# A change to a kernel

A Trainium2 kernel in raw Bass. Each change is traced through the code before it is run; then its result is given, and at the end why.

## The inputs

From the reference program:

~~~python
kernel_name = 'mk_decoder_preln_d1_seqx_r4_25f238'
~~~

The reference program's inputs, by name, type and shape:

~~~text
x: float32 [16, 128, 512]
ctx_2048: float32 [16, 128, 512]
mask_BxS2_bk0: bool [16, 128]
L0_attn_Wq: float32 [512, 512]
L0_attn_bq: float32 [512]
L0_attn_Wk: float32 [512, 512]
L0_attn_bk: float32 [512]
L0_attn_Wv: float32 [512, 512]
L0_attn_bv: float32 [512]
L0_attn_Wo: float32 [512, 512]
L0_attn_bo: float32 [512]
L0_attn_alibi_slopes: float32 [16]
L0_ffn_gate_w: float32 [512, 1536]
L0_ffn_up_w: float32 [512, 1536]
L0_ffn_down_w: float32 [1536, 512]
L0_ffn_gate_scale: float32 [1536]
L0_ffn_up_scale: float32 [1536]
L0_ffn_down_scale: float32 [512]
~~~

## The kernel

This version passes the check below. Parts that the changes do not touch are left out, as marked.

~~~python
from contextlib import ExitStack
import concourse.bass as bass
from concourse import mybir
B, S, D, H, F = 16, 128, 512, 16, 1536
HD = D // H
P = 128
KT = D // P
GT = 4
G = B // GT
TG = GT * S
HG = H // 4
FT = F // P
EPS = 1e-5
CAP = 30.0
X_SCALE = float(D) ** -0.5
NEG = 1e30
UNBOUNDED = 3e38
EXPONENT_BITS = 0x7F800000
MIN_NORMAL = 2.0 ** -6
ROUNDER = 1.5 * 2.0 ** 20
TO_NAN = 3.4028234663852886e38 / 464.0
ALU = mybir.AluOpType
ACT = mybir.ActivationFunctionType
AX = mybir.AxisListType
# ... lines 25 to 45 left out
def before_slot(g, k):
    if is_now(g, G - 1) and k // 2 + 1 == HG:
        return []
    return [("QK"[k % 2], k // 2 + 1)]
def after_slot(k):
    return [("N", i) for i in range(GT)] if k == 2 * HG - 3 else []
def is_now(g, n):
    return isinstance(g, int) and g == n
def slot_items(g, k):
    if is_now(g, 0):
        return []
    return [(n, k - lag) for n, lag in (("RO", 4), ("PT", 3), ("XS", 2), ("T2", 1)) if 0 <= k - lag < GT]
FIRST_USES = len(attention_order(0))
LOOP_USES = len(attention_order(1))
NPB = 4
NSB = 2
BEFORE_WO = 2
NORM_AT = 9
LAST_USES = len(attention_order(G - 1))
assert LOOP_USES % NPB == 0 and 2 * FT % 8 == 0 and 2 * FT % (8 - NPB) == 0
Q_BUFS = 3
SLABS = 3 * HG
HEAD_SLABS = SLABS // 3
SLABS_AT = [range(HEAD_SLABS + k, HEAD_SLABS + k + 1) if k < SLABS - HEAD_SLABS else () for k in range(2 * HG)]
def build(nc, x, memT, mem, mask, wT, bq, bk, bv, bo, slopes, gate_w, up_w, down_w, gate_s, up_s, down_s, out):
    quantized = nc.dram_tensor("quantized", [FT, 3, P, 512], F32).ap()
    with ExitStack() as ctx:
        def sb(name, shape, dt, where=ctx):
            return where.enter_context(nc.sbuf_tensor(name, shape, dt))
        def sem(name):
            return ctx.enter_context(nc.semaphore(name))
        bank = [ctx.enter_context(nc.psum_tensor(f"bank{n}", [P, 512], F32)) for n in range(8)]
# ... lines 78 to 85 left out
        minus_half = sb("minus_half", [P, GT], F32)
        gate_c = sb("gate_c", [P, FT], F32)
        up_c = sb("up_c", [P, FT], F32)
        half_gate = sb("half_gate", [P, FT], F32)
        fuse_c = sb("fuse_c", [P, FT], F32)
        R_WO, R_XT, R_CT, R_END = 12288, 16384, 20480, 24576
        reduced = sb("reduced", [P, R_END], F32R)
# ... lines 93 to 99 left out
        cT_lo = reduced[:, R_CT + 2048:R_END].rearrange("p (k n) -> p k n", k=KT)
        gu_w = reduced[:, 0:12288].rearrange("p (f w k n) -> p f w k n", f=FT, w=2, k=KT)
        down_q = reduced[:, R_WO:R_WO + 6144].rearrange("p (f n) -> p f n", f=FT)
        FD = (R_XT - R_WO) // 512
        x3 = [(xT_hi, xT_lo)] + [(cT_hi, cT_lo)] * (G - 1)
        att = ExitStack()
        with att:
# ... lines 107 to 110 left out
            alibi = sb("alibi", [P, H, S], F32, att)
            q_w = sb("q_w", [P, Q_BUFS, 512], F32, att)
            q_m = sb("q_m", [P, 2, 512], F32, att)
            q_z = sb("q_z", [P, 512], F32, att)
# ... lines 115 to 135 left out
        with ffn:
            tanh_g = sb("tanh_g", [P, 2, TG], F32, ffn)
            silu2 = sb("silu2", [P, 2, TG], F32, ffn)
            fused = sb("fused", [P, 2, TG], F32, ffn)
            f_parts = sb("f_parts", [P, FT, 2, TG], F32R, ffn)
            f_hi, f_lo = f_parts[:, :, 0], f_parts[:, :, 1]
            y_sb = sb("y_sb", [P, 2, D], F32, ffn)
            down_c = sb("down_c", [P, D], F32, ffn)
        EARLY = 4 * (4 * TG + TG + GT * D + 4 * GT * S + H * S + 512 * (Q_BUFS + 3) + TG + 2 * D)
        LATE_SLICE = (EARLY - 3 * 2 * 4 * TG) // (2 * 4 * TG)
# ... lines 146 to 154 left out
        bn_done, var_ready, eps_added, rstd_ready, xn_ready = (
            sem("bn_done"), sem("var_ready"), sem("eps_added"), sem("rstd_ready"), sem("xn_ready"))
        proj_filled = [sem(f"proj_filled{n}") for n in range(NPB)]
        proj_drained = [sem(f"proj_drained{n}") for n in range(NPB)]
        xT_hi_ready, v_ready, k_ready, q_ready = (
# ... lines 160 to 168 left out
        xs_step, xs_ready, xs_exped, xs_weight, x2_added = (
            sem("xs_step"), sem("xs_ready"), sem("xs_exped"), sem("xs_weight"), sem("x2_added"))
        q_loaded = [sem(f"q_loaded{n}") for n in range(Q_BUFS)]
        q_stored = [sem(f"q_stored{n}") for n in range(Q_BUFS)]
        q_step, q_prepared, q_rounded, q_pool = sem("q_step"), sem("q_prepared"), sem("q_rounded"), sem("q_pool")
        gu_loaded = [sem(f"gu_loaded{n}") for n in range(FT)]
        down_loaded, down_late_loaded, down_c_loaded = sem("down_loaded"), sem("down_late_loaded"), sem("down_c_loaded")
        filled = [sem(f"filled{n}") for n in range(8)]
# ... lines 177 to 180 left out
        y_stored = [sem(f"y_stored{n}") for n in range(2)]
        def proj_use(item, g):
            if isinstance(g, int):
                n = uses_start(g) + attention_order(g).index(item)
                return n % NPB, n // NPB
            n = FIRST_USES + attention_order(1).index(item)
            return n % NPB, n // NPB + (g - 1) * (LOOP_USES // NPB)
        def uses_start(g):
            if g == 0:
                return 0
            return FIRST_USES + (min(g, G - 1) - 1) * LOOP_USES + (LAST_USES if g >= G else 0)
        def uses_before(b_, g):
            return (FIRST_USES + NPB - 1 - b_) // NPB + (g - 1) * (LOOP_USES // NPB)
        PROJ_END = 2 * (uses_start(G) + len(attention_order(G))) // NPB
        def epilogue_slot(f, slot):
            if 1 <= f - 3 < 2 * HG:
                slot(f - 3)
        def ffn_use(item, g):
            name, n = item
# ... lines 200 to 203 left out
                b_, u = n, 4 * (g - 1)
            elif name == "D":
                b_, u = GT + n, 4 * g
            else:
                at = 2 * n + "GU".index(name)
                b_, u = at % 8, 1 + 4 * (g - 1) + at // 8
            return b_, u + (0 if b_ < NPB else 2 * FT // (8 - NPB))
        def t3_use(g, i):
            return ffn_use(("T3", i), g)
        def gu_use(item, g):
            return ffn_use(item, g)
        def token_tile(g, i):
            if isinstance(g, int):
                return x_res[:, g * GT + i, :]
            return x_res[:, bass.ds(g * GT + i, 1), :].rearrange("p a n -> p (a n)")
        def next_group_tile(g, i):
            return token_tile(0 if is_now(g, G - 1) else g + 1, i)
        def wait_apart(e, semaphore, value):
            e.wait_ge(semaphore, value)
            if not isinstance(value, int):
                e.nop(nofuse=True)
        def wait_proj(e, item, g):
            b, n = proj_use(item, g)
            e.wait_ge(proj_filled[b], n + 1)
            return proj_bank[b]
        def proj_sem(item, g):
            return proj_drained[proj_use(item, g)[0]]
        block = ctx.enter_context(nc.Block())
        @block.sync
        def _(sp):
            x_t = x.rearrange("b s d -> s b d")
            for i in range(GT):
                sp.dma_start(x_res[:, i, :], x_t[:, i, :]).then_inc(x_first_loaded[i], 16)
            for m in (2, 0, 1, 3):
                sp.dma_start(raw[m].rearrange("p (k n) -> p k n", k=KT),
                             wT[m].rearrange("(k p) n -> p k n", p=P)).then_inc(raw_loaded[m], 16)
            for dst, src in ((bq_c[:], bq), (bk_c[:], bk), (gate_c[:], gate_s), (up_c[:], up_s),
                             (slope_b[:], slopes.partition_broadcast(P)), (bv_b[:], bv.partition_broadcast(P)),
                             (bo_b[:], bo.partition_broadcast(P)),
                             (mask_u8[:].rearrange("p b s -> p (b s)"), mask.partition_broadcast(P))):
                sp.dma_start(dst, src).then_inc(params_loaded, 16)
            sp.wait_ge(w_lo_made, 3)
            sp.dma_start(x_res[:, GT:B, :], x_t[:, GT:B, :]).then_inc(x_rest_loaded, 16)
            def quantize_slab(g, hg, c):
                n = 3 * hg + c
                f = (g - 1) * HG + hg
                src = (gate_w, up_w)[c].rearrange("(k p) (f m) -> f p k m", p=P, m=P) if c < 2 else \
                    down_w.rearrange("(f p) n -> f p n", p=P)
                dst = q_w[:, n % Q_BUFS, :]
                if n >= Q_BUFS:
                    wait_apart(sp, q_stored[n % Q_BUFS], 16 * (n // Q_BUFS) + (g - 1) * (16 * SLABS // Q_BUFS))
                if c < 2:
                    dst = dst.rearrange("p (k m) -> p k m", k=KT)
                    sp.dma_start(dst, src[bass.ds(f, 1)].rearrange("a p k m -> p (a k) m"))\
                        .then_inc(q_loaded[n % Q_BUFS], 16)
                else:
                    sp.dma_start(dst, src[bass.ds(f, 1)].rearrange("a p n -> p (a n)"))\
                        .then_inc(q_loaded[n % Q_BUFS], 16)
            def store_slab(g, hg, c):
                n = 3 * hg + c
                f = (g - 1) * HG + hg
                wait_apart(sp, q_rounded, n + 1 + (g - 1) * 12)
                sp.dma_start(quantized[bass.ds(f, 1), c].rearrange("a p n -> p (a n)"), q_w[:, n % Q_BUFS, :])\
                    .then_inc(q_stored[n % Q_BUFS], 16)
            def load_memT(g, i):
                b = (g - 1) * GT + i
                n = i % 2
                if i >= 2:
                    bk_, u = proj_use(("XS", i - 2), g)
                    wait_apart(sp, proj_filled[bk_], u + 1)
                sp.dma_start(memT_sb[:, n], memT[bass.ds(b, 1)].rearrange("a (k p) m -> p (a k) m", p=P))\
                    .then_inc(memT_loaded[n], 16)
            def load_mem(g, i):
                b = (g - 1) * GT + i
                n = i % 2
                if i >= 2:
                    bk_, u = proj_use(("RO", i - 2), g)
                    wait_apart(sp, proj_filled[bk_], u + 1)
                sp.dma_start(mem_sb[:, n], mem[bass.ds(b, 1)].rearrange("a m d -> m (a d)"))\
                    .then_inc(mem_loaded[n], 16)
            def iteration(g):
                between = {Q_BUFS - 1: [(load_memT, 0), (load_mem, 0), (load_memT, 1), (load_mem, 1)],
                           8: [(load_memT, 2)], 9: [(load_memT, 3)], 10: [(load_mem, 2)], 11: [(load_mem, 3)]}
                slabs = [(hg, c) for hg in range(HG) for c in range(3)]
                for n, (hg, c) in enumerate(slabs):
                    if n >= Q_BUFS:
                        store_slab(g, *slabs[n - Q_BUFS])
                    quantize_slab(g, hg, c)
                    for load, i in between.get(n, []):
                        load(g, i)
                for slab in slabs[-Q_BUFS:]:
                    store_slab(g, *slab)
                for i in (2, 3):
                    bk_, u = proj_use(("RO", i), g)
                    wait_apart(sp, proj_filled[bk_], u + 1)
                for n in range(Q_BUFS):
                    wait_apart(sp, q_stored[n], g * (16 * SLABS // Q_BUFS))
            with sp.Fori(1, G - 1) as g:
                iteration(g)
            iteration(G - 1)
            for i in range(2):
                load_memT(G, i)
                load_mem(G, i)
            b_, u = proj_use(("K", HG - 1), G - 1)
            sp.wait_ge(proj_filled[b_], u + 1)
            between = {7: [(load_memT, 2), (load_memT, 3)], 10: [(load_mem, 2), (load_mem, 3)]}
            for f in range(FT):
                for load, i in between.get(f, []):
                    load(G, i)
                sp.dma_start(gu_w[:, f].rearrange("p w k n -> p w (k n)").bitcast(F32),
                             quantized[f, 0:2].rearrange("w p n -> p w n")).then_inc(gu_loaded[f], 16)
            b_, u = proj_use(("WO", GT - 1), G)
            sp.wait_ge(proj_filled[b_], u + 1)
            sp.dma_start(down_q[:, 0:FD].bitcast(F32), quantized[0:FD, 2].rearrange("f p n -> p f n"))\
                .then_inc(down_loaded, 16)
            b_, u = gu_use(("U", FT - 1), 0)
            sp.wait_ge(filled[b_], u + 1)
            sp.dma_start(down_q[:, FD:].bitcast(F32), quantized[FD:, 2].rearrange("f p n -> p f n"))\
                .then_inc(down_late_loaded, 16)
            for i in (2, 3):
                b_, u = proj_use(("RO", i), G)
                sp.wait_ge(proj_drained[b_], 2 * (u + 1))
            sp.dma_start(down_c[:], down_s.partition_broadcast(P)).then_inc(down_c_loaded, 16)
            def store_out(g):
                for i in range(GT):
                    wait_apart(sp, y_ready, i + 1 + g * GT)
                    sp.dma_start(out[bass.ds(g * GT + i, 1)].rearrange("a s d -> s (a d)"), y_sb[:, i % 2, :])\
                        .then_inc(y_stored[i % 2], 16)
            with sp.Fori(0, G) as g:
                store_out(g)
            sp.wait_ge(y_stored[0], 16 * B // 2)
            sp.wait_ge(y_stored[1], 16 * B // 2)
        @block.gpsimd
        def _(pool):
            pool.memset(identity[:], 0.0).then_inc(consts_made, 1)
            pool.memset(ones[:], 1.0).then_inc(consts_made, 1)
            pool.memset(minus_half[:], -0.5).then_inc(consts_made, 1)
            pool.iota(rel[:], pattern=[[-1, S]], base=0, channel_multiplier=1,
                      allow_small_or_imprecise_dtypes=True).then_inc(rel_made, 1)
            pool.memset(qbd[:], 0.0).then_inc(qbd_zeroed, 1)
            pool.wait_ge(consts_made, 3)
            pool.affine_select(out=identity[:], in_=identity[:], compare_op=ALU.not_equal, fill=1.0,
                               base=0, pattern=[[-1, P]], channel_multiplier=1).then_inc(identity_made, 1)
            def norm_scale(n):
                wait_apart(pool, var_ready, n * GT + GT)
                pool.tensor_scalar(var_eps[:], mv[:, :, 1], EPS, 1.0, ALU.add, ALU.mult).then_inc(eps_added, 1)
                pool.wait_ge(eps_added, n + 1)
                pool.tensor_tensor(rstd[:], var_eps[:], minus_half[:], ALU.pow).then_inc(rstd_ready, 1)
            def low_part(g, hg):
                m = g * HG + hg
                pool.wait_ge(ctx_hi, m + 1)
                pool.tensor_tensor(cT_lo[:, hg, :], ctxT[:], cT_hi[:, hg, :].bitcast(F32), ALU.subtract)\
                    .then_inc(ctx_lo, 1)
            def causal(g, hg):
                for i in range(GT):
                    wait_apart(pool, exped, (g * HG + hg) * GT + i + 1)
                    pool.affine_select(out=probs[:, i], in_=probs[:, i], compare_op=ALU.is_ge, fill=0.0,
                                       base=0, pattern=[[0, 4], [1, S]], channel_multiplier=-1).then_inc(masked, 1)
            def round_slab(g, n):
                w, m = q_w[:, n % Q_BUFS, :], q_m[:, n % 2, :]
                at = (g - 1) * SLABS + n
                pool.wait_ge(q_prepared, 2 * at + 2)
                pool.tensor_tensor(w, w, m, ALU.add).then_inc(q_pool, 1)
                pool.wait_ge(q_pool, at + 1)
                pool.tensor_tensor(w, w, m, ALU.subtract).then_inc(q_rounded, 1)
            def rounds(g, slabs):
                if not is_now(g, 0):
                    for n in slabs:
                        round_slab(g, n)
            def add_bo(g, tiles=range(GT)):
                for i in tiles:
                    wait_apart(pool, xn_ready, (GT if is_now(g, 0) else 2 * g * GT))
                    pool.tensor_tensor(token_tile(g, i), token_tile(g, i), bo_b[:], ALU.add).then_inc(bo_added, 1)
            def heads(g):
                for hg in range(HG):
                    if is_now(g, 0) and hg == 1:
                        add_bo(0)
                    causal(g, hg)
                    if hg > 0:
                        low_part(g, hg - 1)
                    rounds(g, SLABS_AT[2 * hg])
                    rounds(g, SLABS_AT[2 * hg + 1])
                    if hg == 1:
                        norm_scale(2 * g + 1)
            norm_scale(0)
            pool.wait_ge(params_loaded, 16 * 8)
            heads(0)
            def iteration(g):
                low_part(g - 1, HG - 1)
                rounds(g, (0, 1))
                add_bo(g)
                rounds(g, (2, 3))
                norm_scale(2 * g)
                heads(g)
            with pool.Fori(1, G - 1) as g:
                iteration(g)
            iteration(G - 1)
            low_part(G - 1, HG - 1)
            def ffn_lows(g):
                for f in range(FT):
                    if is_now(g, 0) and f == BEFORE_WO:
                        norm_scale(2 * G)
                    if is_now(g, 0) and f == NORM_AT:
                        norm_scale(2 * G + 1)
                    pool.wait_ge(f_hi_ready, g * FT + f + 1)
                    pool.tensor_tensor(f_lo[:, f, :], fused[:, f % 2, :], f_hi[:, f, :].bitcast(F32),
                                       ALU.subtract).then_inc(f_lo_ready, 1)
            ffn_lows(0)
            with pool.Fori(1, G - 1) as g:
                norm_scale(g + 2 * G + 1)
                ffn_lows(g)
            ffn_lows(G - 1)
        @block.scalar
        def _(act):
            def weight_high(m):
                act.wait_ge(raw_loaded[m], 16)
                dst = w_hi[:, m] if m < 3 else wo_hi
                act.activation(dst.rearrange("p k n -> p (k n)"), raw[m], ACT.Copy).then_inc(w_hi_made, 1)
            def x_high(name, i, g):
                src = wait_proj(act, (name, i), g)
                act.activation(xT_hi[:, :, i * S:(i + 1) * S], src[:].rearrange("p (k s) -> p k s", k=KT),
                               ACT.Copy).then_inc(xT_hi_ready, 1)
            def k_out(g, hg):
                src = wait_proj(act, ("K", hg), g)
                act.activation(kT[:], src[:], ACT.Identity, bias=bk_c[:, hg % HG:hg % HG + 1])\
                    .then_inc(proj_sem(("K", hg), g), 2)
            def q_out(g, hg):
                src = wait_proj(act, ("Q", hg), g)
                if is_now(g, 0) and hg == 0:
                    act.wait_ge(qbd_zeroed, 1)
                    act.wait_ge(params_loaded, 16 * 8)
                for j in range(4):
                    rows = slice(HD * j, HD * (j + 1))
                    ins = act.activation(qbd[rows, j, :], src[rows, :], ACT.Identity, bias=bq_c[rows, hg % HG:hg % HG + 1])
                ins.then_inc(proj_sem(("Q", hg), g), 2)
            def softmax_terms(g, hg):
                def tanh(i):
                    act.wait_ge(biased, (g * HG + hg) * GT + i + 1)
                    act.activation(probs[:, i], probs[:, i], ACT.Tanh, scale=1.0 / (float(HD) ** 0.5 * CAP))\
                        .then_inc(tanhed, 1)
                def exp(i):
                    act.wait_ge(tanhed, (g * HG + hg) * GT + i + 1)
                    act.activation(probs[:, i], probs[:, i], ACT.Exp, scale=CAP).then_inc(exped, 1)
                tanh(0)
                for i in range(1, GT):
                    tanh(i)
                    exp(i - 1)
                exp(GT - 1)
            def context_high(g, hg):
                act.wait_ge(ctx_normed, g * HG + hg + 1)
                act.activation(cT_hi[:, hg, :], ctxT[:], ACT.Copy).then_inc(ctx_hi, 1)
            def slot(g, k):
                for name, i in slot_items(g, k):
                    n = i % 2
                    at = (g - 1) * GT + i
                    if name == "PT":
                        src = wait_proj(act, ("PT", i), g)
                        act.activation(x_pT[:, n, :], src[:, 0:S], ACT.Copy).then_inc(proj_sem(("PT", i), g), 2)
                    if name == "XS":
                        act.wait_ge(xs_ready, at + 1)
                        act.activation(x_sc[:, n, :], x_sc[:, n, :], ACT.Exp, bias=x_bias[:, n:n + 1],
                                       accum_out=x_den[:, n:n + 1]).then_inc(xs_exped, 1)
                    if name == "T2":
                        src = wait_proj(act, ("T2", i), g)
                        act.activation(x2T[:].rearrange("p k s -> p (k s)"), src[:], ACT.Copy)\
                            .then_inc(proj_sem(("T2", i), g), 2)
            def heads(g):
                for hg in range(HG):
                    softmax_terms(g, hg)
                    for k in (2 * hg, 2 * hg + 1):
                        for name, i in before_slot(g, k):
                            (q_out if name == "Q" else k_out)(g, i)
                        if k % 2 == 0 and hg > 0:
                            context_high(g, hg - 1)
                        slot(g, k)
                        for name, i in after_slot(k):
                            x_high(name, i, g)
            weight_high(2)
            for i in range(GT):
                x_high("T1", i, 0)
            for m in (0, 1, 3):
                weight_high(m)
            q_out(0, 0)
            k_out(0, 0)
            heads(0)
            with act.Fori(1, G - 1) as g:
                context_high(g - 1, HG - 1)
                heads(g)
            context_high(G - 2, HG - 1)
            heads(G - 1)
            context_high(G - 1, HG - 1)
            def x3_high(g):
                for i in range(GT):
                    bk_, u = t3_use(g, i)
                    act.wait_ge(filled[bk_], u + 1)
                    act.activation(cT_hi[:, :, i * S:(i + 1) * S], bank[bk_][:].rearrange("p (k s) -> p k s", k=KT),
                                   ACT.Copy).then_inc(x3_hi_ready, 1)
            def high(g, f):
                bk_, u = gu_use(("U", f), g)
                act.wait_ge(drained[bk_], 2 * (u + 1))
                if is_now(g, 0) and f == LATE_SLICE:
                    for b_ in range(NPB):
                        act.wait_ge(proj_drained[b_], PROJ_END)
                act.activation(f_hi[:, f, :], fused[:, f % 2, :], ACT.Copy).then_inc(f_hi_ready, 1)
            def gates(g):
                for f in range(FT):
                    bk_, u = gu_use(("G", f), g)
                    act.wait_ge(filled[bk_], u + 1)
                    act.activation(tanh_g[:, f % 2, :], bank[bk_][:], ACT.Tanh, scale=half_gate[:, f:f + 1])\
                        .then_inc(tanh_ready, 1)
                    if f >= 1:
                        high(g, f - 1)
                    if is_now(g, 0):
                        epilogue_slot(f, lambda k: slot(G, k))
                high(g, FT - 1)
            act.wait_ge(fuse_c_made, 3)
            gates(0)
            x3_high(1)
            with act.Fori(1, G - 1) as g:
                gates(g)
                x3_high(g + 1)
            gates(G - 1)
        @block.vector
        def _(dve):
            def norm_stats(n, i, tile):
                dve.bn_stats(bn[:, i, :], tile).then_inc(bn_done, 1)
            def norm_moments(n):
                for i in range(GT):
                    wait_apart(dve, bn_done, n * GT + i + 1)
                    dve.bn_aggr(mv[:, i, :], bn[:, i, :]).then_inc(var_ready, 1)
            def norm_apply(n, tile):
                dve.wait_ge(rstd_ready, n + 1)
                for i in range(GT):
                    dve.tensor_scalar(xn[:, i, :], tile(i), mv[:, i, 0:1], rstd[:, i:i + 1], ALU.subtract,
                                      ALU.mult).then_inc(xn_ready, 1)
            def norm(n, tile):
                for i in range(GT):
                    norm_stats(n, i, tile(i))
                norm_moments(n)
                norm_apply(n, tile)
            def x_low(name, i, g):
                b_, u = proj_use((name, i), g)
                dve.wait_ge(xT_hi_ready, GT * (g + (name == "N")) + i + 1)
                dve.tensor_tensor(xT_lo[:, :, i * S:(i + 1) * S], proj_bank[b_][:].rearrange("p (k s) -> p k s", k=KT),
                                  xT_hi[:, :, i * S:(i + 1) * S].bitcast(F32), ALU.subtract)\
                    .then_inc(proj_drained[b_], 2)
            def v_out(g, tiles=range(GT)):
                for i in tiles:
                    src = wait_proj(dve, ("V", i), g)
                    dve.tensor_tensor(v[:, i, :], src[:], bv_b[:], ALU.add).then_inc(proj_sem(("V", i), g), 2)
            def wo_out(g, tiles=range(GT)):
                for i in tiles:
                    src = wait_proj(dve, ("WO", i), g)
                    t = token_tile(g - 1, i)
                    dve.wait_ge(bo_added, (g - 1) * GT + i + 1)
                    dve.tensor_tensor(t, src[:], t, ALU.add).then_inc(proj_sem(("WO", i), g), 2)
                    b_, u = proj_use(("WO", i), g)
                    wait_apart(dve, proj_drained[b_], 2 * (u + 1))
                    if i < GT - 1 or is_now(g, G):
                        norm_stats(2 * g, i, t)
            def alibi_add(g, hg):
                m = g * HG + hg
                for i in range(GT):
                    dve.wait_ge(scores_filled, m * GT + i + 1)
                    dve.tensor_tensor(probs[:, i].rearrange("p j s -> p (j s)"), score_bank[i % NSB][:],
                                      alibi[:, 4 * hg:4 * hg + 4].rearrange("p j s -> p (j s)"), ALU.add)\
                        .then_inc(biased, 1)
            def normalize_context(g, hg):
                m = g * HG + hg
                dve.wait_ge(ctx_filled, m + 1)
                if not (is_now(g, 0) and hg == 0):
                    dve.wait_ge(ctx_lo, m)
                dve.reciprocal(ctxT[:], den_bank[:]).then_inc(recip_done, 1)
                dve.wait_ge(recip_done, m + 1)
                dve.tensor_tensor(ctxT[:], ctx_bank[:], ctxT[:], ALU.mult).then_inc(ctx_normed, 1)
            def masks(g):
                at = g - 1
                dve.tensor_copy(mask_cap[:], mask_u8[:, bass.ds(at * GT, GT), :]).then_inc(mask_step, 1)
                dve.wait_ge(mask_step, 1 + at)
                dve.tensor_reduce(valid[:], mask_cap[:], AX.X, ALU.max).then_inc(mask_ready, 1)
                wait_apart(dve, mask_ready, 2 * at + 1)
                dve.tensor_scalar(mask_cap[:], mask_cap[:], UNBOUNDED, -NEG, ALU.mult, ALU.add).then_inc(mask_ready, 1)
            def slot(g, k):
                for name, i in slot_items(g, k):
                    n = i % 2
                    at = (g - 1) * GT + i
                    if name == "XS":
                        src = wait_proj(dve, ("XS", i), g)
                        dve.wait_ge(mask_ready, 2 * g)
                        dve.scalar_tensor_tensor(x_sc[:, n, :], src[:, 0:S], X_SCALE, mask_cap[:, i, :], ALU.mult,
                                                 ALU.min).then_inc(proj_sem(("XS", i), g), 2)
                        b_, u = proj_use(("XS", i), g)
                        dve.wait_ge(proj_drained[b_], 2 * (u + 1))
                        dve.tensor_reduce(x_bias[:, n:n + 1], x_sc[:, n, :], AX.X, ALU.max, negate=True)\
                            .then_inc(xs_ready, 1)
                    if name == "RO":
                        dve.wait_ge(xs_exped, at + 1)
                        dve.reciprocal(x_rec[:, n:n + 1], x_den[:, n:n + 1]).then_inc(xs_weight, 1)
                        dve.wait_ge(xs_weight, 2 * at + 1)
                        dve.tensor_tensor(x_w[:, n:n + 1], x_rec[:, n:n + 1], valid[:, i:i + 1], ALU.mult)\
                            .then_inc(xs_weight, 1)
                        dve.wait_ge(xs_weight, 2 * at + 2)
                        src = wait_proj(dve, ("RO", i), g)
                        t = token_tile(g - 1, i)
                        dve.scalar_tensor_tensor(t, src[:], x_w[:, n:n + 1], t, ALU.mult, ALU.add)\
                            .then_inc(proj_sem(("RO", i), g), 2)
            def prepare_slab(g, n):
                at = (g - 1) * SLABS + n
                w, m, z = q_w[:, n % Q_BUFS, :], q_m[:, n % 2, :], q_z[:]
                dve.wait_ge(q_loaded[n % Q_BUFS], 16 * (n // Q_BUFS + 1) + (g - 1) * (16 * SLABS // Q_BUFS))
                if n > 0:
                    dve.wait_ge(q_prepared, 2 * at)
# ... lines 616 to 622 left out
                dve.tensor_tensor(w, w, z, ALU.add).then_inc(q_prepared, 1)
            def prepares(g, slabs):
                if not is_now(g, 0):
                    for n in slabs:
                        prepare_slab(g, n)
            def heads(g):
                def next_tile(i):
                    return next_group_tile(g, i)
                for hg in range(HG):
                    alibi_add(g, hg)
                    if hg > 0:
                        normalize_context(g, hg - 1)
                    elif not is_now(g, 0):
                        norm_stats(2 * g, GT - 1, token_tile(g - 1, GT - 1))
                        norm_moments(2 * g)
                        norm_apply(2 * g, lambda i: token_tile(g - 1, i))
                    for k in (2 * hg, 2 * hg + 1):
                        slot(g, k)
                        prepares(g, SLABS_AT[k])
                        if k == 3:
# ... lines 643 to 647 left out
                        if k == GT:
                            if not is_now(g, 0):
                                wait_proj(dve, ("T2", GT - 1), g)
                            norm_apply(2 * g + 1, next_tile)
# ... lines 652 to 658 left out
            def weight_low(n, m):
                dve.wait_ge(w_hi_made, n + 1)
                hi, lo = (w_hi[:, m], w_lo[:, m]) if m < 3 else (wo_hi, wo_lo)
                dve.tensor_tensor(lo.rearrange("p k n -> p (k n)"), raw[m],
                                  hi.rearrange("p k n -> p (k n)").bitcast(F32), ALU.subtract)\
                    .then_inc(w_lo_made, 1)
# ... lines 665 to 683 left out
            def iteration(g):
                normalize_context(g - 1, HG - 1)
                v_out(g, (0, 1))
                prepares(g, (0,))
                v_out(g, (2,))
                prepares(g, (1,))
                v_out(g, (3,))
                prepares(g, (2,))
                masks(g)
                wo_out(g, (0, 1))
                prepares(g, (3,))
                wo_out(g, (2, 3))
                heads(g)
# ... lines 697 to 701 left out
            def x3_low(g):
                for i in range(GT):
                    bk_, u = t3_use(g, i)
                    dve.wait_ge(x3_hi_ready, (g - 1) * GT + i + 1)
                    dve.tensor_tensor(cT_lo[:, :, i * S:(i + 1) * S], bank[bk_][:].rearrange("p (k s) -> p k s", k=KT),
                                      cT_hi[:, :, i * S:(i + 1) * S].bitcast(F32), ALU.subtract)\
                        .then_inc(drained[bk_], 2)
            def fuse(g, slices=range(FT)):
                for f in slices:
                    at = g * FT + f
                    bg, ug = gu_use(("G", f), g)
                    bu, uu = gu_use(("U", f), g)
# ... lines 714 to 722 left out
                    if is_now(g, 0):
                        if f == BEFORE_WO:
                            norm_apply(2 * G, lambda i: token_tile(G - 1, i))
                        epilogue_slot(f, lambda k: slot(G, k))
                        if f == NORM_AT - 1:
                            for i in range(GT):
# ... lines 729 to 733 left out
            def y_out(g):
                dve.wait_ge(down_c_loaded, 16)
                for i in range(GT):
# ... lines 737 to 739 left out
                    if i >= 2:
                        dve.wait_ge(y_stored[i % 2], 16 * (i // 2) + g * 32)
                    elif not is_now(g, 0):
                        dve.wait_ge(y_stored[i % 2], g * 32)
                    dve.tensor_tensor(y_sb[:, i % 2, :], bank[bk_][:], down_c[:], ALU.mult).then_inc(drained[bk_], 2)
# ... lines 745 to 749 left out
            norm_moments(2 * G)
            fuse(0, range(BEFORE_WO, FT))
            x3_low(1)
            y_out(0)
# ... lines 754 to 761 left out
        def _(pe):
            def take(item, g):
                b_, u = proj_use(item, g)
                if not (is_now(g, 0) and u == 0):
                    pe.wait_ge(proj_drained[b_], 2 * u)
                return proj_bank[b_], proj_filled[b_]
            def transposes(dst, n, i):
                pe.wait_ge(xn_ready, n * GT + i + 1)
                for k in range(KT):
                    ins = pe.transpose(dst[:, k * S:(k + 1) * S], xn[:, i, k * P:(k + 1) * P], identity[:])
                return ins
            def t1(name, i, g, n):
                dst, done = take((name, i), g)
                transposes(dst, n, i).then_inc(done, 1)
            def products(dst, pairs):
                for n, (stationary, moving) in enumerate(pairs):
                    ins = pe.matmul(dst, stationary, moving, start=(n == 0), stop=(n == len(pairs) - 1))
                return ins
            def v_proj(g):
                if is_now(g, 0):
                    for b_ in range(NPB):
                        pe.wait_ge(proj_drained[b_], 2 * GT // NPB)
                for i in range(GT):
                    dst, done = take(("V", i), g)
                    t = slice(i * S, (i + 1) * S)
                    products(dst[:], [p for k in range(KT) for p in (
                        (xT_hi[:, k, t], w_hi[:, 2, k]), (xT_hi[:, k, t], w_lo[:, 2, k]),
                        (xT_lo[:, k, t], w_hi[:, 2, k]))]).then_inc(done, 1)
            def wo_proj(g):
                pe.wait_ge(ctx_lo, g * HG)
                for i in range(GT):
                    dst, done = take(("WO", i), g)
                    t = slice(i * S, (i + 1) * S)
                    products(dst[:], [p for k in range(KT) for p in (
                        (cT_hi[:, k, t], wo_hi[:, k]), (cT_hi[:, k, t], wo_lo[:, k]),
                        (cT_lo[:, k, t], wo_hi[:, k]))]).then_inc(done, 1)
            def qk_proj(g, name, hg):
                m = "QK".index(name)
                dst, done = take((name, hg), g)
                n = slice(hg % HG * P, (hg % HG + 1) * P)
                products(dst[:], [p for k in range(KT) for p in (
                    (w_hi[:, m, k, n], xT_hi[:, k]), (w_hi[:, m, k, n], xT_lo[:, k]),
                    (w_lo[:, m, k, n], xT_hi[:, k]))]).then_inc(done, 1)
            def scores(g, hg):
                m = g * HG + hg
                if hg == 0 and not is_now(g, 0):
                    for b_ in range(NPB):
                        pe.wait_ge(proj_drained[b_], 2 * uses_before(b_, g))
                else:
                    for name in ("Q", "K"):
                        b_, u = proj_use((name, hg), g)
                        pe.wait_ge(proj_drained[b_], 2 * (u + 1))
                for i in range(GT):
                    t = slice(i * S, (i + 1) * S)
                    if not (is_now(g, 0) and hg == 0 and i < NSB):
                        pe.wait_ge(biased, m * GT - NSB + i + 1)
                    pe.matmul(score_bank[i % NSB][:], kT[:, t], qbd[:, :, t], start=True, stop=True)\
                        .then_inc(scores_filled, 1)
            def context(g, hg):
                m = g * HG + hg
                if not (is_now(g, 0) and hg == 0):
                    pe.wait_ge(ctx_normed, m)
                if hg == 0:
                    b_, u = proj_use(("V", GT - 1), g)
                    pe.wait_ge(proj_drained[b_], 2 * (u + 1))
                    b_, u = proj_use(("V", GT - 2), g)
                    pe.wait_ge(proj_drained[b_], 2 * (u + 1))
                for i in range(GT):
# ... lines 830 to 838 left out
                ins.then_inc(ctx_filled, 1)
            def slot(g, k):
                for name, i in slot_items(g, k):
                    n = i % 2
                    dst, done = take((name, i), g)
                    if name == "T2":
                        transposes(dst, 2 * g, i).then_inc(done, 1)
                    if name == "XS":
                        b_, u = proj_use(("T2", i), g)
                        pe.wait_ge(proj_drained[b_], 2 * (u + 1))
                        pe.wait_ge(memT_loaded[n], 16 * (i // 2 + 1) + (g - 1) * 32)
                        products(dst[:, 0:S], [(x2T[:, k_, :], memT_sb[:, n, k_, :]) for k_ in range(KT)])\
                            .then_inc(done, 1)
                    if name == "PT":
                        pe.wait_ge(xs_exped, (g - 1) * GT + i + 1)
                        pe.transpose(dst[:, 0:S], x_sc[:, n, :], identity[:]).then_inc(done, 1)
                    if name == "RO":
                        b_, u = proj_use(("PT", i), g)
                        pe.wait_ge(proj_drained[b_], 2 * (u + 1))
                        pe.wait_ge(mem_loaded[n], 16 * (i // 2 + 1) + (g - 1) * 32)
                        pe.matmul(dst[:], x_pT[:, n, :], mem_sb[:, n, :], start=True, stop=True).then_inc(done, 1)
            def heads(g):
                for hg in range(HG):
                    scores(g, hg)
                    for k in (2 * hg, 2 * hg + 1):
                        for name, i in before_slot(g, k):
                            if i == HG and name == "Q":
                                for n in range(GT):
                                    b_, u = proj_use(("N", n), g)
                                    pe.wait_ge(proj_drained[b_], 2 * (u + 1))
                            qk_proj(g, name, i)
                        slot(g, k)
                        for name, i in after_slot(k):
                            t1(name, i, g, 2 * g + 1)
# ... lines 873 to 889 left out
            def ffn_take(bk_, u):
                if not (isinstance(u, int) and u == 0):
                    pe.wait_ge(drained[bk_], 2 * u)
                return bank[bk_]
            def t3(g):
                for i in range(GT):
                    bk_, u = t3_use(g, i)
                    dst = ffn_take(bk_, u)
                    transposes(dst, g + 2 * G, i).then_inc(filled[bk_], 1)
            def gate_up(g, slices=range(FT)):
                for i in range(GT if not is_now(g, 0) else 0):
                    bk_, u = t3_use(g, i)
                    pe.wait_ge(drained[bk_], 2 * (u + 1))
                if is_now(g, 0):
                    for i in range(GT):
                        b_, u = proj_use(("N", i), G - 1)
                        pe.wait_ge(proj_drained[b_], 2 * (u + 1))
                for f in slices:
                    pe.wait_ge(gu_loaded[f], 16)
                    if is_now(g, 0) and f == 0:
                        pe.wait_ge(biased, G * HG * GT)
                    if is_now(g, 0) and f == 1:
                        pe.wait_ge(ctx_normed, G * HG)
                    for w, name in ((0, "G"), (1, "U")):
                        bk_, u = gu_use((name, f), g)
                        dst = ffn_take(bk_, u)
                        products(dst[:], [(gu_w[:, f, w, k], part[:, k]) for k in range(KT) for part in x3[g if is_now(g, 0) else 1]])\
                            .then_inc(filled[bk_], 1)
                    if is_now(g, 0):
                        epilogue_slot(f, lambda k: slot(G, k))
            def down(g):
                for i in range(GT):
                    bk_, u = gu_use(("D", i), g)
                    dst = ffn_take(bk_, u)
                    t = slice(i * S, (i + 1) * S)
                    for f in range(FT):
                        if i == 0:
                            pe.wait_ge(f_lo_ready, g * FT + f + 1)
                        if is_now(g, 0) and i == 0 and f in (0, FD):
                            pe.wait_ge(down_loaded if f == 0 else down_late_loaded, 16)
                        for n, part in enumerate((f_hi, f_lo)):
                            ins = pe.matmul(dst[:], part[:, f, t], down_q[:, f], start=(f + n == 0),
                                            stop=(f + n == FT))
                    ins.then_inc(filled[bk_], 1)
            gate_up(0, range(BEFORE_WO))
            wo_proj(G)
            gate_up(0, range(BEFORE_WO, FT))
            for b_ in range(NPB):
                pe.wait_ge(proj_drained[b_], PROJ_END)
# ... lines 939 to 946 left out
def kernel(**inputs):
# ... lines 948 to 951 left out
    def per_partition(vector):
        return np.ascontiguousarray(vector.reshape(-1, P).T)
# ... lines 954 to 967 left out
    args = [nc.dram_tensor(k, v.shape, mybir.dt.from_np(v.dtype), kind="ExternalInput").ap()
            for k, v in arrays.items()]
    out = nc.dram_tensor("out", (B, S, D), F32, kind="ExternalOutput").ap()
# ... lines 971 to 974 left out
~~~

## The check

Each version is built for the chip and then run in the instruction-level simulator with its race detector on. The run must end, and the outputs must be finite and agree with the reference within bounds. A version can fail by a data race, a semaphore race, a deadlock, NaN or inf, wrong values, a read of memory that it has not written, or a refusal by the build. The simulator fills memory that was never written with NaN and refuses most reads of bytes that still belong to an earlier tile.

## Change 1, to the kernel above

~~~diff
--- before.py
+++ after.py
@@ -281,37 +281,51 @@
                     wait_apart(sp, proj_filled[bk_], u + 1)
                 sp.dma_start(mem_sb[:, n], mem[bass.ds(b, 1)].rearrange("a m d -> m (a d)"))\
                     .then_inc(mem_loaded[n], 16)
+            def load_gate_up(f):
+                sp.dma_start(gu_w[:, f].rearrange("p w k n -> p w (k n)").bitcast(F32),
+                             quantized[f, 0:2].rearrange("w p n -> p w n")).then_inc(gu_loaded[f], 16)
+            slabs = [(hg, c) for hg in range(HG) for c in range(3)]
             def iteration(g):
-                between = {Q_BUFS - 1: [(load_memT, 0), (load_mem, 0), (load_memT, 1), (load_mem, 1)],
+                between = {Q_BUFS: [(load_memT, 0), (load_mem, 0), (load_memT, 1), (load_mem, 1)],
                            8: [(load_memT, 2)], 9: [(load_memT, 3)], 10: [(load_mem, 2)], 11: [(load_mem, 3)]}
-                slabs = [(hg, c) for hg in range(HG) for c in range(3)]
-                for n, (hg, c) in enumerate(slabs):
-                    if n >= Q_BUFS:
-                        store_slab(g, *slabs[n - Q_BUFS])
-                    quantize_slab(g, hg, c)
-                    for load, i in between.get(n, []):
+                for n in range(Q_BUFS, SLABS):
+                    for load, i in between.get(n, []) if n == Q_BUFS else []:
                         load(g, i)
-                for slab in slabs[-Q_BUFS:]:
+                    store_slab(g, *slabs[n - Q_BUFS])
+                    quantize_slab(g, *slabs[n])
+                    for load, i in between.get(n, []) if n > Q_BUFS else []:
+                        load(g, i)
+                if is_now(g, G - 1):
+                    b_, u = proj_use(("K", HG - 1), g)
+                    sp.wait_ge(proj_filled[b_], u + 1)
+                done = iter(range(FT - HG) if is_now(g, G - 1) else ())
+                for n, slab in enumerate(slabs[-Q_BUFS:]):
+                    for f in (done if n == Q_BUFS - 1 else [f for f, _ in zip(done, range(3))]):
+                        load_gate_up(f)
                     store_slab(g, *slab)
+                for n in range(Q_BUFS):
+                    wait_apart(sp, q_stored[n], g * (16 * SLABS // Q_BUFS))
+                    if not is_now(g, G - 1):
+                        quantize_slab(g + 1, *slabs[n])
                 for i in (2, 3):
                     bk_, u = proj_use(("RO", i), g)
                     wait_apart(sp, proj_filled[bk_], u + 1)
-                for n in range(Q_BUFS):
-                    wait_apart(sp, q_stored[n], g * (16 * SLABS // Q_BUFS))
+            for slab in slabs[:Q_BUFS]:
+                quantize_slab(1, *slab)
             with sp.Fori(1, G - 1) as g:
                 iteration(g)
             iteration(G - 1)
             for i in range(2):
                 load_memT(G, i)
                 load_mem(G, i)
-            b_, u = proj_use(("K", HG - 1), G - 1)
-            sp.wait_ge(proj_filled[b_], u + 1)
-            between = {7: [(load_memT, 2), (load_memT, 3)], 10: [(load_mem, 2), (load_mem, 3)]}
-            for f in range(FT):
-                for load, i in between.get(f, []):
-                    load(G, i)
-                sp.dma_start(gu_w[:, f].rearrange("p w k n -> p w (k n)").bitcast(F32),
-                             quantized[f, 0:2].rearrange("w p n -> p w n")).then_inc(gu_loaded[f], 16)
+            load_gate_up(FT - 4)
+            load_gate_up(FT - 3)
+            load_memT(G, 2)
+            load_memT(G, 3)
+            load_gate_up(FT - 2)
+            load_gate_up(FT - 1)
+            load_mem(G, 2)
+            load_mem(G, 3)
             b_, u = proj_use(("WO", GT - 1), G)
             sp.wait_ge(proj_filled[b_], u + 1)
             sp.dma_start(down_q[:, 0:FD].bitcast(F32), quantized[0:FD, 2].rearrange("f p n -> p f n"))\
@@ -473,9 +487,9 @@
                     for k in (2 * hg, 2 * hg + 1):
                         for name, i in before_slot(g, k):
                             (q_out if name == "Q" else k_out)(g, i)
+                        slot(g, k)
                         if k % 2 == 0 and hg > 0:
                             context_high(g, hg - 1)
-                        slot(g, k)
                         for name, i in after_slot(k):
                             x_high(name, i, g)
             weight_high(2)
~~~

### Trace

1. The hunks, in order.
- SP gains `load_gate_up(f)`, which issues `quantized[f, 0:2]` to `gu_w[:, f]` and raises `gu_loaded[f]` by 16. `slabs` is hoisted out of `iteration`.
- SP `iteration`: slabs 0..2 are no longer loaded at its start. The first mem loads move to `n == Q_BUFS`. For `G - 1` a wait on K projection `HG - 1` comes early, and gate/up loads are spread between the last three stores through the iterator `done`. Each `q_stored[n]` wait is followed by `quantize_slab(g + 1, ...)`, and the RO waits move to the end.
- SP after the loop: slabs 0..2 of group 1 are loaded first. The 12-trip gate/up loop becomes four explicit loads, FT-4..FT-1, mixed with the mem loads of group G.
- ACT `heads`: `slot(g, k)` now precedes `context_high`.

2. Constants: G = 4, HG = 4, GT = 4, FT = 12, SLABS = 12, Q_BUFS = 3. A group makes four loads and four stores on each `q_w` slot, so `16 * SLABS // Q_BUFS` is 64.

3. Is the prefetch of slabs 0..2 safe? At the end of g = 1, SP waits `q_stored[n] >= 64`, which means slabs n, n+3, n+6 and n+9 are stored. It then issues `quantize_slab(2, ...)` into slot n. Each store waited on `q_rounded`, so DVE and Pool had finished with the slot. At g = 2 the threshold is 128 and the load is for group 3; at g = 3 (an int) no prefetch is made. For a register g, `is_now` is False, so the prefetch is emitted in the loop. The slab index is `(g + 1 - 1) * HG + hg`, at most 11.

4. Can `q_loaded[n]` be met by the wrong increment? DVE waits for 16 + (g-1)*64 on a group's first slab: 16, 80, 144. The load that brings the semaphore to 80 is issued only after the slot's fourth load (64) was consumed, rounded and stored. One load per semaphore is in flight, so the count is unambiguous. This satisfies the Trainium skill's DMA page, which says that only the full increment shows that data landed and that two in-flight DMAs sharing a semaphore can confuse the count.

5. Does the moved mem loading change its order? Formerly the four loads followed quantize 2 and preceded store 0. Now at n = 3 they come before `store_slab(g, *slabs[0])`, which is the same place. The buffers are refilled in the next group only after the RO 2 and RO 3 waits that end the iteration; XS 2 and XS 3 precede those on PE. The loads at n = 8..11 keep their positions after quantize n.

6. Could the early K wait block SP in g = 3? K3 is projected at k = 5, before slot 5. At n = 11, `load_mem(3, 3)` waits on RO 1, which is in slot 5, after K3 on PE. The K3 wait is thus already met. RO 1 needs the second buffer's first load, issued at n = 3; slab 8, stored at n = 11, is prepared at k = 4. No cycle appears.

7. Is `gu_w` free and is its source written? PE's last Q, K and V products precede or equal K3, as V is projected earlier and Q3 is at k = 4. `f` 0..7 belong to groups 1 and 2, whose stores SP awaited at 128 on all three slots. `f` 8..11 are loaded after the g = 3 waits at 192. The addresses and ordering hold for whichever slices are actually loaded.

8. Which slices are loaded? The lines are
`done = iter(range(FT - HG) if is_now(g, G - 1) else ())`
`for f in (done if n == Q_BUFS - 1 else [f for f, _ in zip(done, range(3))]):`
For g = 3, `done` runs over 0..7. `zip` pulls from its first argument before its second.
- n = 0: pairs (0,0), (1,1), (2,2). On the fourth pull `done` yields 3, then `range(3)` is exhausted; `zip` stops and 3 is discarded. Loaded: 0, 1, 2.
- n = 1: pairs (4,0), (5,1), (6,2). The fourth pull takes 7 and discards it. Loaded: 4, 5, 6.
- n = 2: `done` is empty. Nothing is loaded.

9. Does another line load slices 3 and 7? The explicit calls are FT-4..FT-1, which are 8, 9, 10, 11. The printed code has no other increment of `gu_loaded`. Therefore `gu_loaded[3]` and `gu_loaded[7]` stay at 0.

10. Who waits for them? PE `gate_up` does `pe.wait_ge(gu_loaded[f], 16)` for every f in its slices. `gate_up(0, range(BEFORE_WO))` passes f = 0, 1; `wo_proj(G)` runs; `gate_up(0, range(2, FT))` passes f = 2 and then stops at f = 3 for ever.

11. What of the other engines? After slices 8 and 9, SP calls `load_memT(G, 2)`, which waits on XS 0 of group G. That is in slot k = 2, emitted by `epilogue_slot` at f = 5 on PE, and never reached. ACT waits on `filled` for G3 and DVE on later products. Nothing can release PE, on any schedule.

12. Does the ACT reordering fail earlier? `context_high(g, hg - 1)` waits on `ctx_normed`, raised by DVE's `normalize_context` before DVE's slots of that hg. That in turn needs `ctx_lo` only for the previous head group, whose `context_high` ACT issued one hg earlier. ACT's slot items at k = 2, 4, 6 wait for PE and DVE slots, and DVE reaches those without the delayed `ctx_hi`. `ctxT` stays protected by `ctx_lo`. `context` is partly left out, but the printed waits of `wo_proj` on `ctx_lo` come later. This closes without a cycle.

13. Weighing: the prefetch, the mem loads, the early K wait and the ACT swap all close. The dropped iterator elements are certain, being decided in Python when the instructions are emitted, and no printed access before that point is unordered. The forecast is a hang with PE waiting on `gu_loaded[3]`.

Verdict before the run: it deadlocks (chance of passing: 2 in 100).

### Result

The version deadlocked.

~~~text
DeadlockException: Deadlock detected!
simulate(): machine quiescent with 21 timeline(s) still parked — deadlock:
  core 0 I-1540: parked on SemWait { wait: SyncWait { sync_type: semaphore, id: 189, ant_name: Some("filled6"), wait_mode: sem_ge_imm, wait_value: Some(2), wait_reg: None }, receive_overhead_ns: 8 }
  core 0 I-2801: parked on SemWait { wait: SyncWait { sync_type: semaphore, id: 200, ant_name: Some("tanh_ready"), wait_mode: sem_ge_imm, wait_value: Some(4), wait_reg: None }, receive_overhead_ns: 11 }
  core 0 I-391: parked on SemWait { wait: SyncWait { sync_type: semaphore, id: 124, ant_name: Some("proj_filled1"), wait_mode: sem_ge_imm, wait_value: Some(34), wait_reg: None }, receive_overhead_ns: 0 }
  core 0 I-4988: parked on SemWait { wait: SyncWait { sync_type: semaphore, id: 171, ant_name: Some("gu_loaded3"), wait_mode: sem_ge_imm, wait_value: Some(16), wait_reg: None }, receive_overhead_ns: 12 }
  core 0 I-934: parked on SemWait { wait: SyncWait { sync_type: semaphore, id: 201, ant_name: Some("f_hi_ready"), wait_mode: sem_ge_imm, wait_value: Some(3), wait_reg: None }, receive_overhead_ns: 35 }
[cut]
~~~

## Trying a fix

Step 8 finds the fault: `gu_loaded3` at 16 is PE's wait from step 10, while `filled6` at 2, `tanh_ready` at 4 and `f_hi_ready` at 3 are its followers. Exchanging the arguments of `zip` stops each pull before `done` loses slice 3 or 7. The message is cut.

~~~diff
--- before.py
+++ after.py
@@ -301,5 +301,5 @@
                 done = iter(range(FT - HG) if is_now(g, G - 1) else ())
                 for n, slab in enumerate(slabs[-Q_BUFS:]):
-                    for f in (done if n == Q_BUFS - 1 else [f for f, _ in zip(done, range(3))]):
+                    for f in (done if n == Q_BUFS - 1 else [f for _, f in zip(range(3), done)]):
                         load_gate_up(f)
                     store_slab(g, *slab)
~~~

The loads become 0..2, 3..5 and 6, 7, so every `gu_loaded[f]` reaches 16. The new risk is late: feed-forward tiles may overlie `q_w` while its last stores still read. Slice 5's `high` follows G 6, which follows XS 0 and `load_memT(G, 0)`, issued after the `q_stored` waits at 192; slices before 5 likely miss `q_w`. The left-out layout leaves some doubt. Chance of passing: 88 in 100.

The patched version passed the check.

The run passes, so all eight early slices load; the patch cures the fault and gives up no overlap or part of the change. It does not prove each hunk alone, and it was not run on a chip. That tiles written late may overlie `q_w` is a guess at left-out lines, as is "slices before 5 likely miss `q_w`"; the run met no race there.

## Why change 1 failed

The deciding rule is Python's: `zip` pulls its arguments from left to right, and an element already pulled is lost when a later argument is exhausted. Before the change, SP's `for f in range(FT)` issued one load per slice, so every wait in `gate_up` had its increment. By the code a chip would hang too, as the missing increments are absent from the program; it was not run there.

The trace in hindsight. Step 8 decided it, by counting the fourth pull of `zip`; steps 9 and 10 carried it to the wait on PE. Step 1 is wrong in one place: slabs 0..2 of group 1 are loaded before `with sp.Fori(1, G - 1) as g:`, not after the loop, which does not touch the cause. Step 11 is loose about DVE's wait on "later products": the message has a wait for `tanh_ready` at 4, which ACT raises after G 3; that this wait is DVE's is inferred, as part of `fuse` is left out. Step 12 rested partly on `context`, which is partly left out. The patched version keeps the slab prefetch, the early K wait and the ACT reordering, so the conclusions of steps 3 to 6 and 12 agree with the simulator's run of them together; no hunk was tested alone, and nothing is shown about the chip for them.

To carry over. When a loop of loads is split into batches drawn from a shared iterator, list every index each batch issues and match it to the semaphores waited on; `zip(iterator, range(k))` loses one element per batch while the iterator still has one.
